# A change to a kernel

A Trainium2 kernel in Tile. Each change is traced through the code before it is run; then its result is given, and at the end why.

## The inputs

From the reference program:

~~~python
kernel_name = 'mk_prb_d2_jaxref_r8_37a456'
~~~

The reference program's inputs, by name, type and shape:

~~~text
L0_attn_x: float32 [32, 256, 128]
L0_attn_Wq: float32 [128, 128]
L0_attn_Wk: float32 [128, 128]
L0_attn_Wv: float32 [128, 128]
L0_attn_Wo: float32 [128, 128]
L0_ffn_gate_w: float32 [12, 128]
L0_ffn_expert_bias: float32 [12]
L0_ffn_w1: float32 [8, 256, 128]
L0_ffn_w2: float32 [8, 128, 256]
L1_attn_Wq: float32 [4, 128, 128]
L1_attn_Wk: float32 [4, 128, 128]
L1_attn_Wv: float32 [4, 128, 128]
L1_attn_Wg: float32 [4, 128, 128]
L1_attn_Wo: float32 [4, 128, 128]
L1_attn_W1: float32 [4, 128, 256]
L1_attn_W2: float32 [4, 256, 128]
L1_attn_ln_scale: float32 [128]
L1_attn_ln_bias: float32 [128]
L1_attn_gn_scale: float32 [4, 128]
L1_attn_gn_bias: float32 [4, 128]
L1_ffn_gate_w: float32 [8, 128]
L1_ffn_w_up: float32 [8, 384, 128]
L1_ffn_w_down: float32 [8, 128, 192]
L1_ffn_sg_gate: float32 [192, 128]
L1_ffn_sg_up: float32 [192, 128]
L1_ffn_sg_down: float32 [128, 192]
~~~

## The kernel

This version passes the check below. Parts that the changes do not touch are left out, as marked.

~~~python
from contextlib import ExitStack
import numpy as np
import concourse.bass as bass
import concourse.bass_types as bass_types
import concourse.tile as tile
from concourse import mybir
from concourse._compat import with_exitstack
from concourse.masks import make_identity
F32 = mybir.dt.float32
U32 = mybir.dt.uint32
BF16 = mybir.dt.bfloat16
AF = mybir.ActivationFunctionType
# ... lines 13 to 15 left out
P = 128
TB = 4
NTOK = TB * P
EPS = 1e-5
NEG = -1e30
H0, D0 = 16, 8
E0, EF0 = 12, 8
L1, H1, D1 = 4, 8, 16
E1, HALF = 8, 192
C_ACTIVE = 7
LATE = 4
RANKS = (10, 11, 12, 13)
LAST, BEHIND = 6, 20
HC = HALF // 2
NT = 39
class Step:
    def __init__(self, *args, **kwargs):
# ... lines 33 to 48 stand in the diff
R_ROUTE = 7
R_BACK = 6
R_FRONT = 6
# ... lines 52 to 57 stand in the diff
    def start_of(self, s):
        if any(a.end is None for a in s.after):
            return None
        start = max([self.busy.get(s.engine, 0.0), s.at] + [a.end for a in s.after])
        for tag in set(s.take):
            n = s.take.count(tag)
# ... lines 64 to 69 stand in the diff
            for run in runs:
                run, r = run if isinstance(run, tuple) else (run, [rank])
                self.heads.append([run, next(run), r])
        while self.heads and not until():
            starts = [self.start_of(h[1]) for h in self.heads]
            first = min(s for s in starts if s is not None)
            n = min(
                (n for n, s in enumerate(starts) if s is not None and s <= first + NEARLY),
                key=lambda n: (self.heads[n][2][0], n),
            )
# ... lines 80 to 85 stand in the diff
            s.end = start + s.time + s.lag
            for tag in s.drop:
                self.free[tag].append(s.end)
            self.heads[n][1] = next(run, None)
            if self.heads[n][1] is None:
                self.heads.pop(n)
@with_exitstack
def tile_two_layers(ctx: ExitStack, tc: tile.TileContext, t: dict, out: bass.AP):
    nc = tc.nc
    x = t["x"]
    NB = x.shape[0] // NTOK
    xv = x.rearrange("(b t p) d -> b p t d", t=TB, p=P)
    ov = out.rearrange("(b t p) d -> b p t d", t=TB, p=P)
    perm = ctx.enter_context(tc.tile_pool(name="perm", bufs=1))
# ... lines 100 to 103 left out
    NJ = NB * TB
# ... lines 105 to 117 left out
    def rstd_by_steps(small, ve, n, bufs=None):
        r, y, a, c = (
            small.tile([P, n], F32, tag=f"{tag}{n}", name=tag, bufs=bufs) for tag in ("rstd", "rs_y", "rs_a", "rs_c")
# ... lines 121 to 124 left out
        nc.vector.tensor_tensor(a, y, y, ALU.mult)
        nc.vector.tensor_tensor(a, a, ve, ALU.mult)
        nc.vector.scalar_tensor_tensor(c, a, -10.0 / 3.0, a, ALU.add, ALU.mult)
        nc.vector.scalar_tensor_tensor(c, c, 5.0, y, ALU.add, ALU.mult)
        nc.vector.tensor_tensor(a, c, c, ALU.mult)
        nc.vector.scalar_tensor_tensor(a, a, -0.5 * 0.375**3, ve, ALU.mult, ALU.mult)
# ... lines 131 to 137 stand in the diff
        def big(name):
            return small.tile(shape, F32, tag=f"{name}{E}", name=name)
        def one(name):
            return small.tile([P, TB], F32, tag=f"{name}_1", name=name)
# ... lines 142 to 152 left out
        lg2 = big("lg2")
        nc.vector.scalar_tensor_tensor(lg2, oh1, NEG, lg, ALU.mult, ALU.add)
        m2, _ = first_max(lg2, 1)
        d, ex = one("d"), one("ex")
        nc.vector.tensor_tensor(d, m2, m1, ALU.subtract)
# ... lines 158 to 164 stand in the diff
        nc.vector.tensor_tensor(w[:, :, 1], ex, w[:, :, 0], ALU.mult)
        return a
    def slots(tag, oh, ntile, deps):
        E = EF0
        used = ("w",) * 3 + ("a",) * 3
        a = Step("DVE", 0.7, deps, take=used)
# ... lines 171 to 181 left out
        before, total = (sums[:, i, :].rearrange("p (j e) -> p j e", e=E) for i in range(2))
        nc.tensor.matmul(sums[:, 0, :], lhsT=sortc["below"], rhs=m_, start=True, stop=True)
        nc.tensor.matmul(sums[:, 1, :], lhsT=sortc["ones"], rhs=m_, start=True, stop=True)
        def running(a, n, bufs, after, time):
            k, i = 1, 0
            while k < n:
                after = Step("DVE", time, [after])
# ... lines 189 to 228 left out
            done, sortc["tiles"], ends.unsqueeze(1).to_broadcast([P, ntile, E]), ALU.is_ge
# ... lines 230 to 241 left out
    def const(name, eng=None, pool=perm):
        src = t[name]
        dst = pool.tile(list(src.shape), F32, tag=name, name=name)
        (eng or nc.sync).dma_start(dst, src)
        return dst
# ... lines 247 to 253 stand in the diff
            "route": 3, "tile": 6,
        }
        first = {"qa": 2, "ka": 2, "q2": 2, "av": 2, "big": 10, "ot": 2, "on": 2, "oo": 2, "back": 3, "ready": 3}
        second = {
            "chain": C_ACTIVE, "X": C_ACTIVE, "va": 3, "big": 5, "qh": 3, "kh": 2, "xl": 2, "rk": 2, "kt": 2, "gT": 3, "st": 3,
            "yT": 2, "yt": 2, "yn": 2, "z": 2, "fin": 2,
        }
        home = {tag: wk for tag in both}
# ... lines 262 to 267 left out
        def buf(tag, *shape):
            if tag in psums:
                return psums[tag].tile([P, *shape], F32, tag=tag, name=f"p_{tag}")
            return home[tag].tile([P, *shape], F32, tag=tag, name=tag, bufs=count[tag])
        w = Weave()
        att = ExitStack()
        share(att, s=3, mm=2)
# ... lines 275 to 287 stand in the diff
        identb = apool.tile([P, P], BF16, tag="identb", name="identb")
        nc.vector.tensor_copy(identb, ident)
        mask = apool.tile([P, 2, P], BF16, tag="mask", name="mask")
        nc.vector.tensor_copy(mask, cbf)
        avs = []
        for i in range(2):
            va = apool.tile([P, TB, H0, 32], F32, tag=f"va{i}", name="va")
# ... lines 295 to 303 stand in the diff
        vecs = const("vecs", nc.scalar)
        gate1 = const("gate1", nc.scalar)
        desc1 = const("desc1", nc.scalar)
        ln_s, ln_b = vecs[:, 0:1], vecs[:, 1:2]
        shared = perm.tile([P, 4 * HC + 2 * P], F32, tag="shared", name="shared")
# ... lines 309 to 312 left out
        def statistics(x, dep):
# ... lines 314 to 316 left out
            mv = small.tile([P, TB, 2], F32, tag="mv", name="mv")
# ... lines 318 to 321 left out
            ve = small.tile([P, TB], F32, tag="ve", name="ve")
# ... lines 323 to 338 stand in the diff
            w = buf("w", 4 * HC + 2 * P)
# ... lines 340 to 346 stand in the diff
            a = Step("PE", 0.45, [x_], take=("mm", "xT"), drop=("xg",))
# ... lines 348 to 364 stand in the diff
            a = Step("PE", 1.72, deps, take=("s", "big"))
# ... lines 366 to 369 left out
            a = Step("ACT", 0.93, [a], drop=("s",), table="silu")
# ... lines 371 to 386 left out
        def gated(w, x, deps):
            hidden = []
            for c in range(2):
                a = Step("PE", 1.72, deps, take=("s", "sg", "a"))
                yield a
                ps = buf("s", 2, NTOK)
# ... lines 393 to 403 stand in the diff
                hidden.append(h)
# ... lines 405 to 417 left out
        def second_expert(n):
            w, xgT, deps = yield from gathered(n, lambda: rows_of[1], "ud", 4 * HC + 2 * P)
# ... lines 420 to 424 left out
        def add_experts(x, b, source, wt, dep, tail):
            g = []
            for i in range(TB):
                for k in range(2):
                    s = Step("POOL", 1.27, tail, take=("yk",) if k == 0 else (), lag=2.6)
                    yield s
                    if k == 0:
                        yk = buf("yk", 2, P)
                    nc.gpsimd.indirect_dma_start(
                        yk[:, k, :], None, ys, bass.IndirectOffsetOnAxis(ap=source()[:, b * TB + i, k : k + 1], axis=0)
# ... lines 435 to 441 stand in the diff
                        x[:, i, :], yk[:, k, :], wt[:, b * TB + i, k : k + 1], x[:, i, :], ALU.mult, ALU.add
# ... lines 443 to 470 stand in the diff
                nc.tensor.matmul(pl[:, i, :], lhsT=xnT[:, i * P : (i + 1) * P], rhs=gate0, start=True, stop=True)
            o = few.tile([P, TB, 2, E0], F32, tag="o", name="o")
            w = few.tile([P, TB, 2], F32, tag="wo", name="wo")
            def logits():
                lg = few.tile([P, TB, E0], F32, tag="lg0", name="lg0")
# ... lines 476 to 482 stand in the diff
            nc.vector.tensor_reduce(w0[:, js, :], o[:, :, :, 0:EF0], AX.X, ALU.add)
            nc.vector.tensor_tensor(w0[:, js, :], w0[:, js, :], w, ALU.mult)
            nc.vector.tensor_tensor(w, w, w0[:, js, :], ALU.subtract)
            wz = few.tile([P, TB], F32, tag="wz", name="wz")
            nc.vector.tensor_reduce(wz, w, AX.X, ALU.add)
            for i in range(TB):
# ... lines 489 to 495 stand in the diff
            yield a
# ... lines 497 to 507 stand in the diff
                for i in range(TB):
                    j = b * TB + i
                    for k in range(2):
                        s = Step() if k == 0 else marks[j]
                        yield s.be("POOL", 1.27, [l], drop=("xg",) if (i, k) == (TB - 1, 1) else (), lag=2.6)
# ... lines 513 to 547 left out
        def masked(banks, which):
            for n in range(4):
                for i in range(4):
# ... lines 551 to 554 left out
                    dst = banks[n][part, :, cols]
                    nc.tensor.matmul(
                        dst,
                        lhsT=identb[rows, rows],
                        rhs=m.unsqueeze(1).to_broadcast(list(dst.shape)),
                        start=False,
                        stop=True,
                        skip_group_check=True,
# ... lines 563 to 569 stand in the diff
            deps = []
            for c in range(2):
                a = Step("PE", 0.88, [l], take=("mm", "qa") if c == 0 else ("mm",))
                yield a
                if c == 0:
                    qa = buf("qa", 2, NTOK)
# ... lines 576 to 581 left out
            for c in range(2):
# ... lines 583 to 599 left out
                deps.append(a)
            a = Step("PE", 0.93, [l], take=("mm", "av"), drop=("xT",))
            yield a
            va, mw = avs.pop(0)
            pv = buf("mm", TB, P)
            for i in range(TB):
# ... lines 606 to 612 stand in the diff
                pv.rearrange("p t (g u d) -> p (t g) u d", u=2, d=D0),
            )
            mv = mw.rearrange("p t c (g u r) -> p t g c u r", u=2, r=16)
            q2 = None
            def carry(s):
# ... lines 618 to 623 left out
                for c in range(2):
                    for i in range(2):
                        nc.tensor.transpose(pm[:, c, i, :], mw[:, 2 * s + i, c, :], ident)
                yield carried[b][s].be("DVE", 0.62, [a], drop=("mm",) if s == 0 else ("mm", "qa"))
                q_ = slice(2 * s * P, 2 * s * P + 2 * P)
                nc.vector.tensor_tensor(
                    q2[:, :, q_], pm.rearrange("p c i n -> p c (i n)"), qa[:, :, q_], ALU.add
                )
# ... lines 632 to 638 stand in the diff
                    for gp in range(2):
# ... lines 640 to 650 left out
                for gp in range(2):
                    tops.append(Step("DVE", 1.2, [a], drop=("s",)))
                    yield tops[-1]
                    for c in range(2):
                        nc.vector.tensor_reduce(
                            mv[:, 2 * s, 2 * gp : 2 * gp + 2, c, :, 9],
                            ps[gp][:, :, 2 * c : 2 * c + 2, :],
                            AX.X,
                            ALU.max,
# ... lines 660 to 666 stand in the diff
                        for gg in range(2):
                            r = rows32(gp, gg)
                            nc.tensor.matmul(
                                ps[gp][:, gg, :, :],
                                lhsT=qa[r, c, k0 + P : k0 + 2 * P],
# ... lines 672 to 677 left out
                    for gp in range(2):
                        tops.append(Step("DVE", 1.14, [a], drop=("s",)))
                        yield tops[-1]
                        nc.vector.tensor_reduce(
                            mv[:, 2 * s + 1, 2 * gp : 2 * gp + 2, c, :, 9], ps[gp], AX.X, ALU.max, negate=True
                        )
                yield from carry(s)
                st[b] = (q2, ka, va, mw, v_)
# ... lines 686 to 692 stand in the diff
                    for gp in range(2):
                        for gg in range(2):
                            r = rows32(gp, gg)
                            if c is None:
# ... lines 697 to 721 left out
                es, deps = [], []
                for gp in range(2):
                    deps.append(Step("ACT", 0.95, [a], drop=("s",), table="exp"))
                    yield deps[-1]
                    e = buf("big", 2, 4, P)
                    nc.scalar.activation(e, ps[gp], AF.Exp)
                    es.append(e)
                return es, deps
# ... lines 730 to 736 stand in the diff
                    po = buf("mm", 2, 2 * P)
                for u in range(2):
                    for kb in range(2):
                        for j in range(4):
                            gp, gg = divmod(j, 2)
                            nc.tensor.matmul(
# ... lines 743 to 746 left out
                                else e0[0][gp][:, gg, 2 * u : 2 * u + 2, :].rearrange("p q n -> p (q n)"),
# ... lines 748 to 750 left out
                                tile_position=(0, 32 * j),
# ... lines 752 to 758 stand in the diff
                a = Step("PE", 0.45, [a], take=("mm", "on"), drop=("ot",))
# ... lines 760 to 777 left out
            def project(s, on, dep):
                a = Step("PE", 0.25, [on[1]], take=("mm", "oo"), drop=("on",))
                yield a
# ... lines 781 to 791 stand in the diff
                    nc.tensor.matmul(py[:, qt, :], lhsT=oo[:, qt, :], rhs=l0w[:, 5, :], start=True, stop=True)
                a = Step("DVE", 0.34, [a, dep], drop=("mm",))
                yield a
                dst = x[:, 2 * s : 2 * s + 2, :]
                nc.vector.tensor_tensor(dst, py, dst, ALU.add)
                return a
            po = None
            first_take = ("back",)
            yield Step("SP", 0.0, [carried[b][0]])
            q2, ka, va, mw, v_ = st[b]
            e1 = yield from scores(0)
            first_take = ()
            e0 = yield from scores(0, 0)
            yield from weigh(0, 0, e0, e1, ("big", "big"))
            e0 = yield from scores(0, 1)
            a = yield from weigh(0, 1, e0, e1, ("big",) * 4)
# ... lines 808 to 814 stand in the diff
            yield from project(0, on, l)
            yield from weigh(1, 0, f0, f1, ("big", "big", "back"))
            f0 = yield from scores(1, 1)
            a = yield from weigh(1, 1, f0, f1, ("big",) * 4 + ("ka", "q2", "av", "ready"))
# ... lines 819 to 848 stand in the diff
                nc.tensor.matmul(pl[:, i, :], lhsT=xnT[:, i * P : (i + 1) * P], rhs=gate1, start=True, stop=True)
# ... lines 850 to 855 left out
            routed[b].end = s.end
            hidden, a = yield from gated(shared, xnT, [a])
# ... lines 858 to 875 stand in the diff
            a = Step("ACT", 0.68, [a], drop=("mm",))
            yield a
            xl = buf("xl", NTOK)
            nc.scalar.activation(xl, ps, AF.Identity, scale=ln_s, bias=ln_b)
            return xl, a
        def retention(l, X, dep):
            xl, x_ = yield from normed(X, dep)
            k_ = []
            for s in range(2):
                a = Step("PE", 0.89, [x_], take=("mm", "rk", "kt") if s == 0 else ("mm", "rk"))
                yield a
                if s == 0:
                    kt = buf("kt", TB, 2, P)
                pk = buf("mm", NTOK)
                for i in range(2):
                    tok = slice((2 * s + i) * P, (2 * s + i + 1) * P)
                    nc.tensor.matmul(
                        pk[:, 2 * i * P : 2 * (i + 1) * P],
                        lhsT=xl[:, tok],
                        rhs=wr[:, l, 0:2, :].rearrange("p w n -> p (w n)"),
                        start=True,
                        stop=True,
# ... lines 898 to 904 stand in the diff
                        r[:, w, :].rearrange("p (n w) -> p n w", w=2),
                        pairs if w == 0 else pairs[:, :, ::-1],
                        turns[:, w, :].rearrange("p (n w) -> p n w", w=2),
                        ALU.mult,
# ... lines 909 to 915 left out
            a = Step("PE", 0.89, [x_], take=("mm", "va"))
# ... lines 917 to 919 left out
            for i in range(TB):
# ... lines 921 to 927 stand in the diff
                pv.rearrange("p t (g u d) -> p t g u d", u=2, d=D1),
            )
            for w in range(2):
                a = Step("PE", 0.45, k_, take=("mm", "qh" if w == 0 else "kh"))
                yield a
                pt = buf("mm", NTOK)
# ... lines 934 to 945 stand in the diff
                yield kh_[1]
                nc.vector.tensor_scalar(kh[:, 1, :], pt, masks[:, 5:6], None, ALU.mult)
            a = Step("PE", 0.87, [x_], take=("mm", "gT"), drop=("xl",))
# ... lines 949 to 955 stand in the diff
            a = Step("PE", 0.46, k_ + [v_], take=("mm", "st"))
            yield a
            pst = buf("mm", 2, P)
            vh = va.rearrange("p t (g u) (v d) -> p t g (u v) d", u=2, d=D1)[:, :, :, ::3, :]
            for s in range(2):
# ... lines 961 to 972 stand in the diff
# ... lines 973 to 1006 left out
# ... lines 1007 to 1013 stand in the diff
# ... lines 1014 to 1023 left out
                for i in range(TB):
                    for g in range(4):
                        nc.tensor.matmul(
# ... lines 1027 to 1031 left out
                            skip_group_check=True,
# ... lines 1033 to 1039 stand in the diff
            a = Step("PE", 0.45, [a], take=("mm", "yt"), drop=("yT",))
# ... lines 1041 to 1065 stand in the diff
            yn = buf("yn", TB, P)
            nc.gpsimd.tensor_tensor(
                yn.rearrange("p t (h d) -> p (t h) d", d=D1), yv, r.unsqueeze(2).to_broadcast([P, NG, D1]), ALU.mult
            )
            a = Step("PE", 0.45, [a], take=("mm", "z"), drop=("yn",))
# ... lines 1071 to 1081 left out
            nc.gpsimd.tensor_tensor(z, z, gT, ALU.mult)
            a = Step("PE", 0.89, [a], take=("mm",), drop=("z",))
            yield a
            po = buf("mm", TB, P)
            for i in range(TB):
# ... lines 1087 to 1093 stand in the diff
        def feed_forward(l, X, dep):
            xl, a = yield from normed(X, dep)
            a = Step("PE", 1.72, [a], take=("s", "big"), drop=("xl",))
# ... lines 1097 to 1107 left out
            for i in range(TB):
                for f in range(2):
                    nc.tensor.matmul(
                        py[:, i, :],
                        lhsT=hs[:, f, i * P : (i + 1) * P],
                        rhs=w2r[:, l, f, :],
# ... lines 1114 to 1125 stand in the diff
            for l in range(L1):
# ... lines 1127 to 1148 stand in the diff
        )
        carried = [[Step(), Step()] for _ in range(NB)]
        cleared, done0, done1 = ([Step() for _ in range(NT)] for _ in range(3))
        ready = {"w12": Step(), "ud": Step()}
        scattered = {name: [Step() for _ in range(NJ)] for name in ready}
        rows_of, slot_of, st = [], [], {}
# ... lines 1155 to 1169 stand in the diff
        att.close()
        share(ph, s=2, mm=4)
        cpool = ph.enter_context(tc.tile_pool(name="retention", bufs=1, side="right"))
# ... lines 1173 to 1192 stand in the diff
            nc.gpsimd.memset(va, 0.0)
            vas.append(va)
        ranks = [[RANKS[0]] for _ in range(NB)]
        w.go(
# ... lines 1197 to 1210 left out
def _constants():
# ... lines 1212 to 1214 left out
    after = np.where(p[None, :] > row, NEG, 0.0).astype(f)
# ... lines 1216 to 1222 left out
    kc = np.zeros((P, 2, 2, S), f)
# ... lines 1224 to 1235 left out
    turns = np.stack([np.stack([w * decay[:, :, None], g * w / decay[:, :, None]], 1) for w, g in (
        (np.repeat(cos[:, None], H1, 1), 1.0), (np.repeat(sin[:, None], H1, 1), -1.0))], 1)
    turns = turns.reshape(2, P, 2, 2 * P).transpose(1, 2, 0, 3).reshape(P, 2, NTOK)
    hm = (p[:, None] // D1) == (p[None, :] // D1)
    cm = (p[:, None] == p[None, :]) - ((p[:, None] // D1) == (p[None, :] // D1)) / D1
# ... lines 1241 to 1251 left out
        "tiles": np.broadcast_to(np.arange(NT, dtype=f)[:, None], (P, NT, EF0)),
# ... lines 1253 to 1312 left out
~~~

## The check

Each version is built for the chip and then run in the instruction-level simulator with its race detector on. The run must end, and the outputs must be finite and agree with the reference within bounds. A version can fail by a data race, a semaphore race, a deadlock, NaN or inf, wrong values, a read of memory that it has not written, or a refusal by the build. The simulator fills memory that was never written with NaN and refuses most reads of bytes that still belong to an earlier tile. Tile gives a tile its slot at its first write; tiles of one tag take their slots in the order in which the code first writes them, while other ready work may be reordered; a deadlock over slots is found when the kernel is built.

## Change 1, to the kernel above

~~~diff
--- before.py
+++ after.py
@@ -33,16 +33,18 @@
         self.end = None
         if args:
             self.be(*args, **kwargs)
-    def be(self, engine, time, after=(), take=(), drop=(), lag=None, table=None, at=0.0):
+    def be(self, engine, time, after=(), take=(), drop=(), lag=None, table=None, at=0.0, tiled=(False, False)):
         self.engine, self.time, self.after, self.take, self.drop, self.table = engine, time, after, take, drop, table
         self.lag = LAGS[engine] if lag is None else lag
-        self.at = at
+        self.at, self.tiled = at, tiled
         return self
 LAGS = {"PE": 0.25, "DVE": 0.15, "ACT": 0.18, "POOL": 0.12, "SP": 0.2}
 TABLE_LOAD = 1.3
+TILING = 0.095
 NEARLY = 0.05
 PACE = 10.0
 SCATTER = (2, 20)
+CLEAR = 4.0
 FINISH, SECOND = 50, 25
 R_PREP = 7
 R_FIRST = 4
@@ -52,6 +54,7 @@
 class Weave:
     def __init__(self):
         self.free, self.busy, self.table, self.heads, self.held = {}, {}, None, [], ()
+        self.tiled = False
     def give(self, buffers, at=0.0):
         for tag, n in buffers.items():
             self.free[tag] = [at] * n
@@ -64,6 +67,8 @@
             if tag in self.held or len(self.free[tag]) < n:
                 return None
             start = max(start, sorted(self.free[tag])[n - 1])
+        if s.engine == "PE" and s.tiled[0] and not self.tiled:
+            start += TILING
         return start + TABLE_LOAD if s.table not in (None, self.table) else start
     def go(self, *groups, until=lambda: False):
         for rank, runs in groups:
@@ -80,6 +85,8 @@
             run, s, _ = self.heads[n]
             start = starts[n]
             self.table = s.table or self.table
+            if s.engine == "PE":
+                self.tiled = s.tiled[1]
             for tag in s.take:
                 self.free[tag].remove(min(self.free[tag]))
             self.busy[s.engine] = start + s.time
@@ -131,7 +138,7 @@
         nc.vector.scalar_tensor_tensor(r, a, 1.5 * 0.375, c, ALU.add, ALU.mult)
         return r
     def top2(small, logits, desc, E, oh, w, dep):
-        a = Step("DVE", 2.1, [dep], drop=("mm",))
+        a = Step("DVE", 2.75, [dep], drop=("mm",))
         yield a
         lg = logits()
         shape = [P, TB, E]
@@ -158,7 +165,7 @@
         a = Step("ACT", 0.15, [a], table="exp")
         yield a
         nc.scalar.activation(ex, d, AF.Exp)
-        a = Step("DVE", 0.4, [a])
+        a = Step("DVE", 0.5, [a])
         yield a
         nc.vector.tensor_scalar(d, ex, 1.0, None, ALU.add)
         nc.vector.reciprocal(w[:, :, 0], d)
@@ -247,7 +254,7 @@
     with ExitStack() as ph:
         ph.enter_context(tc.manual_schedule())
         wk = ph.enter_context(tc.tile_pool(name="work", bufs=2))
-        small = ph.enter_context(tc.tile_pool(name="small", bufs=7))
+        small = ph.enter_context(tc.tile_pool(name="small", bufs=16))
         few = ph.enter_context(tc.tile_pool(name="few", bufs=2))
         both = {
             "xr": 4, "xh": 3, "xT": 4, "w": 3, "xg": 4, "sg": 2, "a": 3, "yg": 2, "yk": 4,
@@ -275,13 +282,16 @@
         apool = att.enter_context(tc.tile_pool(name="attention", bufs=1, side="right"))
         home.update({tag: apool for tag in first})
         count.update(first)
+        fro = ExitStack()
+        fpool = fro.enter_context(tc.tile_pool(name="front", bufs=1))
+        home["qa"] = fpool
         gate0 = const("gate0")
         ebias = const("ebias", nc.scalar)
         desc0 = const("desc0", nc.scalar)
         masks = const("masks", nc.scalar)
         l0w = const("l0w", pool=apool)
         qb = const("qb", nc.scalar, apool)
-        kc = const("kc", nc.scalar, apool)
+        kc = const("kc", nc.scalar, fpool)
         cbf = buf("big", 2, P)
         nc.scalar.dma_start(cbf, t["causal"])
         sortc = {n: const(n, nc.scalar) for n in ("below", "ones", "steps", "tiles", "part")}
@@ -295,9 +305,10 @@
             nc.gpsimd.memset(va, 0.0)
             for u in range(2):
                 nc.gpsimd.memset(va[:, :, u::2, 16 * u + D0 : 16 * u + D0 + 1], 1.0)
-            mw = apool.tile([P, TB, 2, P], F32, tag=f"mw{i}", name="mw")
+            mw = fpool.tile([P, TB, 2, P], F32, tag=f"mw{i}", name="mw")
             nc.gpsimd.memset(mw, 0.0)
             avs.append((va, mw))
+        wv = perm.tile([P, L1, P], F32, tag="wv", name="wv")
         oh = perm.tile([P, NJ, 2, EF0], F32, tag="oh", name="oh")
         w0 = perm.tile([P, NJ, 2], F32, tag="w0", name="w0")
         wt1 = perm.tile([P, NJ, 2], F32, tag="wt1", name="wt1")
@@ -323,16 +334,25 @@
             nc.vector.tensor_scalar(ve, mv[:, :, 1], EPS, None, ALU.add)
             m = small.tile([P, TB], F32, tag="m", name="m")
             nc.vector.tensor_scalar(m, mv[:, :, 0], -1.0, None, ALU.mult)
-            a = Step("POOL", 1.2, [a])
+            a = Step("POOL", 1.3, [a])
             yield a
             r = rstd(small, ve, TB)
             nc.gpsimd.tensor_tensor(m, m, r, ALU.mult)
             return m, r, a
-        def scaled(dst, x, m, r):
-            for i in range(TB):
+        def scaled(tag, x, m, r, dep):
+            a = [Step("ACT", 0.8, [dep], take=(tag,)), Step("DVE", 0.52, [dep])]
+            yield a[0]
+            dst = buf(tag, TB, P)
+            for i in range(2):
                 nc.scalar.activation(
                     dst[:, i, :], x[:, i, :], AF.Identity, scale=r[:, i : i + 1], bias=m[:, i : i + 1]
                 )
+            yield a[1]
+            for i in range(2, TB):
+                nc.vector.tensor_scalar(
+                    dst[:, i, :], x[:, i, :], r[:, i : i + 1], m[:, i : i + 1], ALU.mult, ALU.add
+                )
+            return dst, a
         def gathered(n, rows, table, width):
             w_ = Step("POOL", 1.0, [ready[table]], take=("tile", "w"), lag=4.0)
             yield w_
@@ -340,7 +360,7 @@
             nc.gpsimd.indirect_dma_start(
                 w[:, :width], None, t[table], bass.IndirectOffsetOnAxis(ap=rows()[:, n : n + 1], axis=0)
             )
-            x_ = Step("SP", 0.1, scattered[table], take=("xg",), lag=4.0)
+            x_ = Step("SP", 0.45, scattered[table], take=("xg",), lag=4.0)
             yield x_
             xg = buf("xg", TB, P)
             nc.sync.dma_start(xg, xs[n * NTOK : (n + 1) * NTOK, :].rearrange("(p i) d -> p i d", p=P))
@@ -348,17 +368,17 @@
             yield a
             ps = buf("mm", NTOK)
             turn(ps, xg)
-            a = Step("ACT", 0.53, [a], drop=("mm",))
+            a = Step("ACT", 0.57, [a], drop=("mm",))
             yield a
             xgT = buf("xT", NTOK)
             nc.scalar.copy(xgT, ps)
             return w, xgT, [w_, a]
         def stored(n, py, a, mark):
-            a = Step("DVE", 0.62, [a], drop=("mm",))
+            a = Step("DVE", 0.66, [a], drop=("mm",))
             yield a
             yg = buf("yg", TB, P)
             nc.vector.tensor_copy(yg, py)
-            yield mark.be("SP", 0.1, [a], drop=("yg", "tile"), lag=2.6)
+            yield mark.be("SP", 0.45, [a], drop=("yg", "tile"), lag=2.6)
             nc.sync.dma_start(ys[n * NTOK : (n + 1) * NTOK, :].rearrange("(p i) d -> p i d", p=P), yg)
         def first_expert(n):
             w, xgT, deps = yield from gathered(n, lambda: rows_of[0], "w12", 4 * P)
@@ -393,11 +413,11 @@
                 for f in range(2):
                     lo = (2 * f + c) * HC
                     nc.tensor.matmul(ps[:HC, f, :], lhsT=w[:, lo : lo + HC], rhs=x, start=True, stop=True)
-                a = Step("ACT", 0.5, [a], table="silu")
+                a = Step("ACT", 0.57, [a], table="silu")
                 yield a
                 sg = buf("sg", NTOK)
                 nc.scalar.activation(sg[:HC], ps[:HC, 0, :], AF.Silu)
-                a = Step("DVE", 0.62, [a], drop=("s", "sg"))
+                a = Step("DVE", 0.66, [a], drop=("s", "sg"))
                 yield a
                 h = buf("a", NTOK)
                 nc.vector.tensor_tensor(h[:HC], sg[:HC], ps[:HC, 1, :], ALU.mult)
@@ -435,7 +455,7 @@
                     )
                 g.append((s, yk))
             for i, (s, yk) in enumerate(g):
-                a = Step("DVE", 0.8, [s, dep], drop=("yk",))
+                a = Step("DVE", 0.7, [s, dep], drop=("yk",))
                 yield a
                 for k in range(2):
                     nc.vector.scalar_tensor_tensor(
@@ -443,28 +463,25 @@
                     )
             return a
         def prepare(b):
-            l = Step("SP", 0.1, take=("xr",), lag=3.5, at=PACE * b)
+            l = Step("SP", 0.45, take=("xr",), lag=3.5, at=PACE * b)
             yield l
             x = buf("xr", TB, P)
             nc.sync.dma_start(x, xv[b])
             m, r, a = yield from statistics(x, l)
-            a = Step("ACT", 0.9, [a], take=("xh",))
-            yield a
-            xn = buf("xh", TB, P)
-            scaled(xn, x, m, r)
-            yield norm0_[b].be("SP", 0.1, [a], lag=2.6)
+            xn, h = yield from scaled("xh", x, m, r, a)
+            yield norm0_[b].be("SP", 0.45, h, lag=2.6)
             nc.sync.dma_start(kept["norm0"][b], xn)
-            a = Step("PE", 0.45, [a], take=("mm", "xT"))
+            a = Step("PE", 0.45, h, take=("mm", "xT"))
             yield a
             ps = buf("mm", NTOK)
             turn(ps, xn)
-            a = Step("ACT", 0.53, [a], drop=("mm",))
+            a = Step("ACT", 0.57, [a], drop=("mm",))
             yield a
             xnT = buf("xT", NTOK)
             nc.scalar.copy(xnT, ps)
-            yield turned_[b].be("SP", 0.1, [a], lag=2.6)
+            yield turned_[b].be("SP", 0.45, [a], lag=2.6)
             nc.sync.dma_start(turned[b], xnT)
-            a = Step("PE", 0.83, [a], take=("mm",), drop=("xT",))
+            a = Step("PE", 0.9, [a], take=("mm",), drop=("xT",))
             yield a
             pl = buf("mm", TB, E0)
             for i in range(TB):
@@ -476,7 +493,7 @@
                 nc.vector.tensor_tensor(lg, pl, ebias.unsqueeze(1).to_broadcast([P, TB, E0]), ALU.add)
                 return lg
             a = yield from top2(few, logits, desc0, E0, o, w, a)
-            a = chosen[b].be("DVE", 1.8, [a], drop=("xh",))
+            a = chosen[b].be("DVE", 2.0, [a], drop=("xh",))
             yield a
             js = slice(b * TB, (b + 1) * TB)
             nc.vector.tensor_copy(oh[:, js, :, :], o[:, :, :, 0:EF0])
@@ -489,7 +506,7 @@
                 nc.vector.scalar_tensor_tensor(
                     x[:, i, :], xn[:, i, :], wz[:, i : i + 1], x[:, i, :], ALU.mult, ALU.add
                 )
-            yield with0_[b].be("SP", 0.1, [a], drop=("xr",), lag=2.6)
+            yield with0_[b].be("SP", 0.45, [a], drop=("xr",), lag=2.6)
             nc.sync.dma_start(kept["with0"][b], x)
         def zeros():
             a = Step("POOL", 0.5, take=("a",))
@@ -497,11 +514,25 @@
             zero = buf("a", NTOK)
             nc.gpsimd.memset(zero, 0.0)
             for i in range(NT):
-                yield cleared[i].be("SP", 0.1, [a], drop=("a",) if i == NT - 1 else (), lag=4.0)
+                last = ("a",) if i == NT - 1 else ()
+                yield cleared[i].be("SP", 0.45, [a], drop=last, lag=4.0, at=20.0 + CLEAR * i)
                 nc.sync.dma_start(xs[i * NTOK : (i + 1) * NTOK, :].rearrange("(p i) d -> p (i d)", p=P), zero)
+        def centre():
+            l = Step("SP", 0.9, take=("big", "big"), lag=3.0, at=25.0)
+            yield l
+            wvt, cm = buf("big", L1, P), buf("big", P)
+            nc.sync.dma_start(wvt, t["wvt"])
+            nc.sync.dma_start(cm, t["cm"])
+            a = Step("PE", 0.9, [l], take=("mm",))
+            yield a
+            pw = buf("mm", L1, P)
+            for l in range(L1):
+                nc.tensor.matmul(pw[:, l, :], lhsT=wvt[:, l, :], rhs=cm, start=True, stop=True)
+            yield Step("ACT", 0.55, [a], drop=("mm", "big", "big"))
+            nc.scalar.copy(wv, pw)
         def scatter(name, norms, stored, marks, to, dep):
             for b in range(NB):
-                l = Step("SP", 0.1, [dep, norms[b]], take=("xg",), lag=2.6)
+                l = Step("SP", 0.45, [dep, norms[b]], take=("xg",), lag=2.6)
                 yield l
                 xg = buf("xg", TB, P)
                 nc.sync.dma_start(xg, stored[b])
@@ -563,7 +594,7 @@
                         tile_position=(32 * r, 32 * i),
                     )
         def front(b):
-            l = Step("SP", 0.1, [turned_[b]], take=("ready", "xT"), lag=2.6)
+            l = Step("SP", 0.45, [turned_[b]], take=("ready", "xT"), lag=2.6)
             yield l
             xnT = buf("xT", NTOK)
             nc.sync.dma_start(xnT, turned[b])
@@ -606,7 +637,7 @@
                 nc.tensor.matmul(
                     pv[:, i, :], lhsT=xnT[:, i * P : (i + 1) * P], rhs=l0w[:, 4, :], start=True, stop=True
                 )
-            v_ = Step("ACT", 0.5, [a], drop=("mm",))
+            v_ = Step("ACT", 0.57, [a], drop=("mm",))
             yield v_
             nc.scalar.copy(
                 va.rearrange("p t (g u) (v d) -> p (t g) (u v) d", u=2, d=16)[:, :, ::3, 0:D0],
@@ -632,7 +663,7 @@
             for s in range(2):
                 k0 = 2 * s * P
                 tops = []
-                a = Step("PE", 1.4, deps, take=("s", "s"))
+                a = Step("PE", 1.37, deps, take=("s", "s"), tiled=(True, True))
                 yield a
                 ps = [buf("s", 2, 4, P) for _ in range(2)]
                 for c in range(2):
@@ -660,7 +691,7 @@
                             negate=True,
                         )
                 for c in range(2):
-                    a = Step("PE", 1.4, deps, take=("s", "s"))
+                    a = Step("PE", 1.37, deps, take=("s", "s"), tiled=(True, True))
                     yield a
                     ps = [buf("s", 2, 2, 2 * P) for _ in range(2)]
                     for gp in range(2):
@@ -686,7 +717,7 @@
         def back(b):
             def scores(s, c=None):
                 q0 = 2 * s * P
-                a = Step("PE", 1.45 if c is None else 1.4, [carried[b][s]], take=("s", "s", "big", "big") + first_take)
+                a = Step("PE", 1.45 if c is None else 1.4, [carried[b][s]], take=("s", "s", "big", "big") + first_take, tiled=(True, True))
                 yield a
                 ps = [buf("s", 2, 4, P) for _ in range(2)]
                 for n in range(4):
@@ -730,7 +761,7 @@
             def weigh(s, c, e0, e1, drop):
                 nonlocal po
                 a = Step(
-                    "PE", 1.45, e0[1] + e1[1] + [v_], take=("mm", "ot") if c == 0 else (), drop=drop
+                    "PE", 1.45, e0[1] + e1[1] + [v_], take=("mm", "ot") if c == 0 else (), drop=drop, tiled=(True, True)
                 )
                 yield a
                 if c == 0:
@@ -752,7 +783,7 @@
                             )
                 return a
             def divided(a):
-                a = Step("ACT", 0.53, [a], drop=("mm",))
+                a = Step("ACT", 0.57, [a], drop=("mm",))
                 yield a
                 oT = buf("ot", 2, 2 * P)
                 nc.scalar.copy(oT, po)
@@ -781,11 +812,11 @@
                 pt = buf("mm", 2, P)
                 for qt in range(2):
                     nc.tensor.transpose(pt[:, qt, :], on[0][:, qt, :], ident)
-                a = Step("ACT", 0.3, [a], drop=("mm",))
+                a = Step("ACT", 0.36, [a], drop=("mm",))
                 yield a
                 oo = buf("oo", 2, P)
                 nc.scalar.copy(oo, pt)
-                a = Step("PE", 0.46, [a], take=("mm",), drop=("oo",))
+                a = Step("PE", 0.54, [a], take=("mm",), drop=("oo",))
                 yield a
                 py = buf("mm", 2, P)
                 for qt in range(2):
@@ -808,7 +839,7 @@
             on = yield from divided(a)
             f1 = yield from scores(1)
             f0 = yield from scores(1, 0)
-            l = Step("SP", 0.1, [with0_[b]], take=("xr",), lag=2.6)
+            l = Step("SP", 0.45, [with0_[b]], take=("xr",), lag=2.6)
             yield l
             x = buf("xr", TB, P)
             nc.sync.dma_start(x, kept["with0"][b])
@@ -819,30 +850,27 @@
             avs.append((va, mw))
             on = yield from divided(a)
             a = yield from project(1, on, l)
-            yield mid_[b].be("SP", 0.1, [a], drop=("xr",), lag=2.6)
+            yield mid_[b].be("SP", 0.45, [a], drop=("xr",), lag=2.6)
             nc.sync.dma_start(kept["mid"][b], x)
         def route(b):
-            l = Step("SP", 0.1, [mid_[b]] + done0, take=("route", "xr"), lag=2.6)
+            l = Step("SP", 0.45, [mid_[b]] + done0, take=("route", "xr"), lag=2.6)
             yield l
             xr = buf("xr", TB, P)
             nc.sync.dma_start(xr, kept["mid"][b])
             a = yield from add_experts(xr, b, lambda: slot_of[0], w0, l, done0)
             m, r, a = yield from statistics(xr, a)
-            a = Step("ACT", 0.9, [a], take=("xh",))
-            yield a
-            xn = buf("xh", TB, P)
-            scaled(xn, xr, m, r)
-            yield normed_[b].be("SP", 0.1, [a], lag=2.6)
+            xn, h = yield from scaled("xh", xr, m, r, a)
+            yield normed_[b].be("SP", 0.45, h, lag=2.6)
             nc.sync.dma_start(kept["norm"][b], xn)
-            a = Step("PE", 0.45, [a], take=("mm", "xT"), drop=("xh",))
+            a = Step("PE", 0.45, h, take=("mm", "xT"), drop=("xh",))
             yield a
             ps = buf("mm", NTOK)
             turn(ps, xn)
-            a = Step("ACT", 0.53, [a], drop=("mm",))
+            a = Step("ACT", 0.57, [a], drop=("mm",))
             yield a
             xnT = buf("xT", NTOK)
             nc.scalar.copy(xnT, ps)
-            s = Step("PE", 0.83, [a], take=("mm",))
+            s = Step("PE", 0.9, [a], take=("mm",))
             yield s
             pl = buf("mm", TB, E1)
             for i in range(TB):
@@ -858,18 +886,15 @@
             a = Step("PE", 1.8, [a], take=("mm",), drop=("a", "a", "xT"))
             yield a
             py = downward(shared, hidden)
-            a = Step("DVE", 0.62, [a], drop=("mm",))
+            a = Step("DVE", 0.66, [a], drop=("mm",))
             yield a
             nc.vector.tensor_tensor(xr, py, xr, ALU.add)
-            yield shared_[b].be("SP", 0.1, [a], drop=("xr", "route"), lag=2.6)
+            yield shared_[b].be("SP", 0.45, [a], drop=("xr", "route"), lag=2.6)
             nc.sync.dma_start(kept["shared"][b], xr)
         def normed(X, dep):
             m, r, a = yield from statistics(X, dep)
-            a = Step("ACT", 0.9, [a], take=("xh",))
-            yield a
-            xh = buf("xh", TB, P)
-            scaled(xh, X, m, r)
-            a = Step("PE", 0.45, [a], take=("mm", "xl"), drop=("xh",))
+            xh, h = yield from scaled("xh", X, m, r, a)
+            a = Step("PE", 0.45, h, take=("mm", "xl"), drop=("xh",))
             yield a
             ps = buf("mm", NTOK)
             turn(ps, xh)
@@ -898,7 +923,7 @@
                     )
                 r = buf("rk", 2, NTOK)
                 for w in range(2):
-                    a = Step("DVE", 0.62, [a], drop=("mm",) if w == 1 else ())
+                    a = Step("DVE", 0.66, [a], drop=("mm",) if w == 1 else ())
                     yield a
                     pairs = pk.rearrange("p (n w) -> p n w", w=2)
                     nc.vector.tensor_tensor(
@@ -921,7 +946,7 @@
                 nc.tensor.matmul(
                     pv[:, i, :], lhsT=xl[:, i * P : (i + 1) * P], rhs=wv[:, l, :], start=True, stop=True
                 )
-            v_ = Step("ACT", 0.53, [a], drop=("mm",))
+            v_ = Step("ACT", 0.57, [a], drop=("mm",))
             yield v_
             nc.scalar.copy(
                 va.rearrange("p t (g u) (v d) -> p t g (u v) d", u=2, d=D1)[:, :, :, ::3, :],
@@ -934,12 +959,12 @@
                 for i in range(TB):
                     nc.tensor.transpose(pt[:, i * P : (i + 1) * P], kt[:, i, w, :], ident)
                 if w == 0:
-                    q_ = Step("ACT", 0.53, [a], drop=("mm",))
+                    q_ = Step("ACT", 0.57, [a], drop=("mm",))
                     yield q_
                     qh = buf("qh", NTOK)
                     nc.scalar.copy(qh, pt)
                     continue
-                kh_ = [Step("ACT", 0.68, [a]), Step("DVE", 0.62, [a], drop=("mm",))]
+                kh_ = [Step("ACT", 0.68, [a]), Step("DVE", 0.66, [a], drop=("mm",))]
                 yield kh_[0]
                 kh = buf("kh", 2, NTOK)
                 nc.scalar.activation(kh[:, 0, :], pt, AF.Copy, scale=masks[:, 4:5])
@@ -949,7 +974,7 @@
             yield a
             pg = buf("mm", NTOK)
             nc.tensor.matmul(pg, lhsT=wr[:, l, 2, :], rhs=xl, start=True, stop=True)
-            g_ = Step("ACT", 0.5, [a], drop=("mm",), table="silu")
+            g_ = Step("ACT", 0.57, [a], drop=("mm",), table="silu")
             yield g_
             gT = buf("gT", NTOK)
             nc.scalar.activation(gT, pg, AF.Silu)
@@ -961,12 +986,12 @@
                 nc.tensor.matmul(
                     pst[:, s, :], lhsT=kt[:, 2 * s, 1, :], rhs=vh[:, 2 * s, :, :, :], start=True, stop=True
                 )
-            st_ = Step("DVE", 0.4, [a], drop=("mm", "kt"))
+            st_ = Step("DVE", 0.35, [a], drop=("mm", "kt"))
             yield st_
             st = buf("st", 2, P)
             nc.vector.tensor_tensor(st, pst, hm.unsqueeze(1).to_broadcast([P, 2, P]), ALU.mult)
             for c in range(2):
-                a = Step("PE", 1.13, [q_] + kh_, take=("s", "s", "big", "big"))
+                a = Step("PE", 1.1, [q_] + kh_, take=("s", "s", "big", "big"), tiled=(True, True))
                 yield a
                 pss = [buf("s", 2, TB, P) for _ in range(2)]
                 for i in range(TB):
@@ -1007,7 +1032,7 @@
                 last = ("st", "qh", "kh", "va") if c == 1 else ()
                 a = Step(
                     "PE", 1.57 if c == 0 else 1.03, [m0, m1] + ([st_] if c == 0 else [a]),
-                    take=("mm", "yT") if c == 0 else (), drop=("big", "big") + last,
+                    take=("mm", "yT") if c == 0 else (), drop=("big", "big") + last, tiled=(c == 1, True),
                 )
                 yield a
                 if c == 0:
@@ -1033,7 +1058,7 @@
                             tile_position=(0, 32 * g),
                         )
             vas.append(va)
-            a = Step("ACT", 0.53, [a], drop=("mm",))
+            a = Step("ACT", 0.57, [a], drop=("mm",))
             yield a
             yT = buf("yT", TB, P)
             nc.scalar.copy(yT, py)
@@ -1041,25 +1066,21 @@
             yield a
             pt = buf("mm", NTOK)
             turn(pt, yT)
-            a = Step("ACT", 0.53, [a], drop=("mm",))
+            a = Step("ACT", 0.57, [a], drop=("mm",))
             yield a
             yt = buf("yt", TB, P)
             nc.scalar.copy(yt, pt.rearrange("p (t d) -> p t d", d=P))
             NG = TB * H1
             yv = yt.rearrange("p t (h d) -> p (t h) d", d=D1)
-            a = Step("ACT", 0.53, [a], take=("yn",))
+            a = Step("ACT", 0.57, [a], take=("yn",))
             yield a
             sq = buf("yn", NG, D1)
-            nc.scalar.activation(sq, yv, AF.Square)
-            a = Step("DVE", 0.6, [a], drop=("yn",))
+            nc.scalar.activation(sq, yv, AF.Square, scale=D1 ** -0.5)
+            a = Step("DVE", 2.75, [a], drop=("yn",))
             yield a
             va_ = small.tile([P, NG], F32, tag="va", name="va", bufs=4)
             nc.vector.tensor_reduce(va_, sq, AX.X, ALU.add)
-            a = Step("ACT", 0.2, [a])
-            yield a
-            nc.scalar.activation(va_, va_, AF.Copy, scale=1.0 / D1, bias=EPS)
-            a = Step("DVE", 1.6, [a])
-            yield a
+            nc.vector.tensor_scalar(va_, va_, EPS, None, ALU.add)
             r = rstd_by_steps(small, va_, NG, 4)
             a = Step("POOL", 1.1, [a], take=("yn",), drop=("yt",))
             yield a
@@ -1087,7 +1108,7 @@
                 nc.tensor.matmul(
                     po[:, i, :], lhsT=z[:, i * P : (i + 1) * P], rhs=wr[:, l, 3, :], start=True, stop=True
                 )
-            a = Step("DVE", 0.62, [a], drop=("mm",))
+            a = Step("DVE", 0.66, [a], drop=("mm",))
             yield a
             nc.vector.tensor_tensor(X, po, X, ALU.add)
             return a
@@ -1114,12 +1135,12 @@
                         start=(f == 0),
                         stop=(f == 1),
                     )
-            a = Step("DVE", 0.62, [a], drop=("mm",))
+            a = Step("DVE", 0.66, [a], drop=("mm",))
             yield a
             nc.vector.tensor_tensor(X, py, X, ALU.add)
             return a
         def chain(b, rank):
-            a = Step("SP", 0.1, [normed_[b]], take=("chain", "X"), lag=2.6)
+            a = Step("SP", 0.45, [normed_[b]], take=("chain", "X"), lag=2.6)
             yield a
             X = buf("X", TB, P)
             nc.sync.dma_start(X, kept["norm"][b])
@@ -1127,22 +1148,22 @@
                 rank[0] = RANKS[l] + (0 if b < NB - LAST else BEHIND)
                 a = yield from retention(l, X, a)
                 a = yield from feed_forward(l, X, a)
-            s = Step("SP", 0.1, [shared_[b] if b < NB - LATE else third_[b]], take=("xr",), drop=("chain",), lag=2.6)
+            s = Step("SP", 0.45, [shared_[b] if b < NB - LATE else third_[b]], take=("xr",), drop=("chain",), lag=2.6)
             yield s
             o = buf("xr", TB, P)
             nc.sync.dma_start(o, kept["shared"][b])
             a = Step("POOL", 1.3, [a, s], drop=("X",))
             yield a
             nc.gpsimd.tensor_tensor(o, X, o, ALU.add)
-            yield second_[b].be("SP", 0.1, [a], drop=("xr",), lag=2.6)
+            yield second_[b].be("SP", 0.45, [a], drop=("xr",), lag=2.6)
             nc.sync.dma_start(kept["shared"][b] if b < NB - LATE else ov[b], o)
         def finish(b):
-            l = Step("SP", 0.1, [(second_ if b < NB - LATE else shared_)[b]] + done1, take=("fin", "xr"), lag=2.6)
+            l = Step("SP", 0.45, [(second_ if b < NB - LATE else shared_)[b]] + done1, take=("fin", "xr"), lag=2.6)
             yield l
             o = buf("xr", TB, P)
             nc.sync.dma_start(o, kept["shared"][b])
             a = yield from add_experts(o, b, lambda: slot_of[1], wt1, l, done1)
-            yield third_[b].be("SP", 0.1, [a], drop=("xr", "fin"), lag=2.6)
+            yield third_[b].be("SP", 0.45, [a], drop=("xr", "fin"), lag=2.6)
             nc.sync.dma_start(ov[b] if b < NB - LATE else kept["shared"][b], o)
         norm0_, turned_, chosen, with0_, mid_, normed_, routed, shared_, second_, third_ = (
             [Step() for _ in range(NB)] for _ in range(10)
@@ -1155,15 +1176,22 @@
         w.give(both)
         w.give(first)
         w.go(
-            (1, [zeros()]),
+            (30, [zeros(), centre()]),
             (R_PREP, [prepare(b) for b in range(NB)]),
             (R_FIRST, [first_expert(n) for n in range(NT)]),
             (0, [(sort0(r), r) for r in [[2]]]),
             (R_ROUTE, [route(b) for b in range(NB)]),
             (R_BACK, [back(b) for b in range(NB)]),
             (R_FRONT, [front(b) for b in range(NB)]),
-            until=lambda: mid_[NB - 1].end is not None,
+            until=lambda: all(c[1].end is not None for c in carried),
         )
+        fro.close()
+        rpool = ph.enter_context(tc.tile_pool(name="weights", bufs=1))
+        wr = const("wr", pool=rpool)
+        w1r = const("w1r", pool=rpool)
+        turns = const("turns", pool=rpool)
+        w2r = const("w2r", pool=rpool)
+        w.go(until=lambda: all(m.end is not None for m in mid_))
         w.held = ("s", "mm")
         w.go(until=lambda: len(w.free["s"]) == 3 and len(w.free["mm"]) == 2)
         w.held = ()
@@ -1173,20 +1201,8 @@
         home.update({tag: cpool for tag in second})
         count.update(second)
         w.give(second, max(m.end for m in mid_))
-        turns = const("turns", pool=cpool)
         hm = const("hm", pool=cpool)
         causal = const("causal01", pool=cpool)
-        wr = const("wr", pool=cpool)
-        w1r = const("w1r", pool=cpool)
-        w2r = const("w2r", pool=cpool)
-        cm = const("cm", pool=cpool)
-        wv = cpool.tile([P, L1, P], F32, tag="wv", name="wv")
-        wvt = buf("rk", L1, P)
-        nc.sync.dma_start(wvt, t["wvt"])
-        for l in range(L1):
-            pw = buf("mm", P)
-            nc.tensor.matmul(pw, lhsT=wvt[:, l, :], rhs=cm, start=True, stop=True)
-            nc.scalar.copy(wv[:, l, :], pw)
         vas = []
         for i in range(second["va"]):
             va = cpool.tile([P, TB, H1, 32], F32, tag=f"cva{i}", name="cva")
~~~

### Trace

1. Hunks in order.
   - `Step`/`Weave`: `tiled`, `TILING`, `CLEAR`; only the order model changes.
   - `top2`: times only.
   - `small`: bufs 7 to 16.
   - A new left-hand pool `front` (`fpool`) takes `qa`, `kc` and `mw0/1`. `wv` moves to `perm`.
   - `scaled`: takes tag `xh` itself and writes tiles 0-1 on ACT and 2-3 on DVE.
   - `zeros`: paced with `at=20.0 + CLEAR * i`.
   - `centre()`: new; uses `big` twice and one `mm`, writes `wv`.
   - `gathered`, `stored`, `front`, `back`, `chain`, `finish`: times and `tiled` flags.
   - `retention`: Square gets a scale; an ACT Copy becomes a DVE add; two DVE steps merge.
   - Tail: `until` waits on `carried`, `fro.close()`, `weights` pool, a second `go`; constants leave `cpool`.

2. `Step`/`Weave`. Could a step reach `s.tiled[0]` without the attribute? A bare `Step()` skips `be`, but only yielded steps become heads, and the printed yields give either a `Step(...)` with arguments or `.be(...)`. Both set `self.tiled`. `Weave.tiled` starts as `False`. The numbers alter emission order only. A step is emitted after `any(a.end is None for a in s.after)` is false and its tags are free, so no dependency is lost.

3. `scaled`. `yield a[0]` is followed by `dst = buf(tag, TB, P)` and ACT writes to `dst[:, 0:2]`. `yield a[1]` is followed by DVE writes to `dst[:, 2:4]`. Is all of `dst` written before `turn(ps, xn)`? The PE step and the store both take `h`, the list of both steps, so both parts are emitted earlier and Tile adds the waits. Each DVE operand is SBUF fp32 with two `[P, 1]` fp32 scalars; the Trainium skill's VectorE page asks that two such scalars share a dtype, and they do. `in*r + m` is what Identity with scale `r` and bias `m` gave. In `prepare`, `a` still names the statistics step until the PE step replaces it, which no later line misuses.

4. Slots of `small`. Tags such as `m` and `rstd4` are not counted by the weave, and `m` and `r` now live until the DVE half runs. Can more than 16 be live in program order? Callers of `statistics` are `prepare` and `route`, each holding an `xr` (4), and `normed`, each holding an `X` (7). 4 + 7 = 11, below 16. With the old 7 that bound would not close; with 16 it does.

5. `few` with bufs=2. `o`, `wo` and `lg0` live from the first `top2` step to `chosen`; `xh` with 3 slots is the only printed count over that stretch. Could three prepares be inside it, so that the third's first write waits on a release emitted later? That needs the short `exp` step delayed while two later batches, paced 10 us apart by `at=PACE * b`, catch up. The new times shift this slightly. The model does not exclude it outright; it stays a small risk.

6. `zeros`. It holds one of three `a` slots until `at` = 20 + 4*38 = 172. Two `gated` runs each holding one `a` and wanting a second would be held up until `zeros` drops its slot. Who wants `a` earlier? `slots`, run by the sort, takes all three `a` slots and so waits until `zeros` drops its slot; `first_expert` takes no `a` and waits on `scattered`, and scattering follows the choosing of all batches. `route` waits on `done0`, which follows the experts. The `cleared` list has one entry per tile, as before; the lines of the sort that would consume it are left out. A scatter emitted before a later clear would be overwritten, but no printed line shows that order.

7. `centre`. `l = Step("SP", ..., take=("big", "big"))` is captured in `[l]` before `for l in range(L1)` reuses the name. `wvt` is 4*128*4 = 2 KiB and `cm` 512 B, inside a `big` slot of 2*4*128*4 = 4 KiB. Both are loaded by DMA before the matmuls. `pw` is `[P, 4, 128]` fp32 = 2048 B, exactly one PSUM bank. Four matmuls with `start=True` share the bank: does each clear damage the earlier ones? The Trainium skill's PSUM page says the flag clears bits over the whole bank but not data, and each group here is a single matmul over its own columns. The values stand. `nc.scalar.copy(wv, pw)` reads after all four.

8. Does `centre` starve `big`? `q2` and `ka` have 2 slots each, dropped only by the last `weigh`, so two backs are active. Each holds at most `e1` and `e0`, four tiles: 8 + 2 = 10 slots, and `centre` needs nothing of theirs apart from `mm`. No cycle. It must finish before `att.close()`: it starts at 25, while all prepares alone start at 10 us spacing and every attention batch follows. Rank 30 loses ties but not whole phases. `wv` is written before `retention` reads it.

9. `fro.close()`. Is every use of `qa`, `kc` and `mw` emitted by then? The loop stops when `c[1].end` is set for every batch, but after setting `s.end` it calls `next(run, None)` before testing `until`. The code behind the yield, the `tensor_tensor` reading `qa[:, :, q_]`, is therefore emitted. `mw` was read by the transposes before it. `carry(1)` is the last act of `front` apart from `st[b] = ...`. The printed lines of `back` only unpack `mw` and return it through `avs.append((va, mw))`, and no front remains to pop it. The printed body of `back` names neither `qa` nor `kc`; some of its lines are left out.

10. Reuse by `weights`. The four DMAs into `rpool` land in bytes that `front` released; they are emitted after all former accesses, so Tile can order them on accesses already in the stream and no cycle arises. Stack order: `front` is the newest printed left-hand pool when closed, and `apool` is on the right. `rpool` enters `ph` before `cpool`, and the close order is the reverse. `home["qa"] = fpool` follows `home.update`, so it is not overwritten.

11. Space. `mw` is 2*4 KiB and `qa` 2*4 KiB; `kc` is `[P, 2, 2, S]` with S left out. `wr` and `turns` give about 8 + 4 KiB, and `w1r`/`w2r` about 4 KiB each. Removing them from `cpool` balances the late phase. The first phase grows by 2 KiB for `wv` and by nine more slots of the small tags. The total cannot be formed since tags and constants are left out, so a refusal for space is possible but not shown.

12. `retention`. Square with scale 16^-0.5 = 0.25 gives x²/16; the reduce gives the mean square; `tensor_scalar(va_, va_, EPS, None, ALU.add)` adds EPS. This equals the old Copy with scale 1/16 and bias EPS. `va_` is SBUF fp32 in place, and Tile orders the DVE read after the write. `yt` has two slots and is dropped after `r` is used, so the four `rstd32` slots suffice.

13. Removed names. `turns`, `wr`, `w1r` and `w2r` are assigned in the same function before the chains start. `cm` becomes local to `centre`; the old code folded it into `wv` and no printed line of the chain reads it.

14. Weighing. No printed line shows a certain fault. The riskiest new access is the reuse of the `front` bytes by the weight DMAs, closed by `until=lambda: all(c[1].end is not None for c in carried)` with the `next(run, None)` before the test. What remains is space from `small`, then a slot cycle over `few`. The forecast is that the version passes.

Verdict before the run: it passes the check (chance of passing: 80 in 100).

### Result

The version passed the check.

## Why change 1 passed

A near version deadlocked:

~~~text
DeadlockException: Deadlock detected!
Tile yk_13032 (needed by I-13035, InstDMACopy from kernel.py::453) is waiting for a slot of tag 'yk' (without tag= or offset=, a tile's tag is its name) of pool 'work' (bufs=4); all of that tag's slots are held by yk_12883, yk_12915, yk_12956, yk_12977.
Tile m_12994 (needed by I-12995, InstTensorScalarPtr from kernel.py::336) is waiting for a slot of tag 'm' (without tag= or offset=, a tile's tag is its name) of pool 'small' (bufs=7); all of that tag's slots are held by m_12739, m_12788, m_12807, m_12841, m_12911, m_12954, m_12972.
If the tiles on a line above must be live at the same time, raise bufs= for their tag or give some of them another tag.
[cut]
~~~

From that version to this one:

~~~diff
--- before.py
+++ after.py
@@ -255,5 +255,5 @@
         ph.enter_context(tc.manual_schedule())
         wk = ph.enter_context(tc.tile_pool(name="work", bufs=2))
-        small = ph.enter_context(tc.tile_pool(name="small", bufs=7))
+        small = ph.enter_context(tc.tile_pool(name="small", bufs=16))
         few = ph.enter_context(tc.tile_pool(name="few", bufs=2))
         both = {
~~~

The place most easily broken is the life of the `m` tile. `m` is first written in `statistics` and last read in `scaled`. `small` slots are not in the weave's `take` and `drop` lists, so the weave limits live `m` tiles only through the counted tiles that their batches hold, such as `xr` and `X`. After the change the last reader is the DVE half: `yield a[1]` is a head of its own, emitted apart from the ACT half, and other batches can write their `m` in between.

The line that keeps it right is `small = ph.enter_context(tc.tile_pool(name="small", bufs=16))`. The counted holders are four `xr` tiles (`prepare`, `route`) and seven `X` tiles (`normed`), at most 11 live `m` tiles.

The near version differs only in `bufs=7`. Its message shows `m_12994`, needed by a `InstTensorScalarPtr`, waiting while seven `m` tiles hold every slot. `yk_13032` waits too, with all four `yk` slots held. A likely reading: the blocked `m` write stands on the DVE queue ahead of DVE work that would release both `m` and `yk`, since `add_experts` also reads `yk` on DVE. The cut message does not print that cycle. The rule, from the message, is that tiles live at once need as many slots.

On a chip. No chip run of this version is shown, and a pass in the simulator leaves that open.

The trace in hindsight. The forecast was right. Step 4 decided it: it asked how many `m` tiles can be live, bounded them by 4 + 7 = 11 and set that against 16 and 7; the near run bears it out. Step 13 holds: `wr`, `w1r`, `turns` and `w2r` are assigned before the last `w.go`, and the chains' first use comes after that. Step 5 is false in its details: the last printed read of `lg0` is the `lg2` line, before `chosen`, the first printed write of `wo` follows the `exp` step, and `xr` with 4 slots is held over that stretch too, so `xh` is not the only printed count; its question stands for `o`. Step 8's count `8 + 2 = 10` leaves out `first_expert`, which also takes a `big` slot. The pass settles the doubts over `few` in step 5 and space in step 11 for this build. Steps 6, 9 and 11 rested partly on left-out lines, and step 8's claim that `centre` finishes before `att.close()` rested on pacing, a guess.

To carry over. When a change moves the last read of a small tile into a separately scheduled step, recount how many such tiles can be live at once from the counted tags that bound their holders, and compare that with the `bufs` of the uncounted pool.
